# A change to a kernel

A Trainium2 kernel in raw Bass. Each change is traced through the code before it is run; then its result is given, and at the end why.

## The inputs

From the reference program:

~~~python
kernel_name = 'mk_gnn_preln_d4_gnn_r8_a6dd3f'
~~~

The reference program's inputs, by name, type and shape:

~~~text
x: float32 [6250, 64]
src: int32 [200000]
dst: int32 [200000]
edge_attr_16: float32 [200000, 16]
edge_attr_32: float32 [200000, 32]
L0_gnn_W_msg: float32 [2, 144, 128]
L0_gnn_b_msg: float32 [2, 128]
L0_gnn_W_ih: float32 [2, 192, 128]
L0_gnn_W_hh: float32 [2, 192, 64]
L0_gnn_b_ih: float32 [2, 192]
L0_gnn_b_hh: float32 [2, 192]
L1_gnn_W1: float32 [64, 128]
L1_gnn_b1: float32 [128]
L1_gnn_W2: float32 [128, 64]
L1_gnn_b2: float32 [64]
L2_gnn_W_l: float32 [64, 64]
L2_gnn_b_l: float32 [64]
L2_gnn_W_r: float32 [64, 64]
L2_gnn_W_e: float32 [16, 64]
L2_gnn_b_e: float32 [64]
L3_gnn_W1: float32 [64, 160]
L3_gnn_b1: float32 [64]
L3_gnn_W2: float32 [64, 64]
L3_gnn_b2: float32 [64]
L3_gnn_w_ih: float32 [192, 64]
L3_gnn_w_hh: float32 [192, 64]
L3_gnn_b_ih: float32 [192]
L3_gnn_b_hh: float32 [192]
~~~

## The kernel

This version passes the check below. Parts that the changes do not touch are left out, as marked.

~~~python
import concourse.bass as bass
from concourse import mybir
from contextlib import ExitStack
P = 128
N = 6250
E = 200000
H = 64
F16, F32 = 16, 32
NT = -(-N // P)
TB = 4
NB = -(-NT // TB)
NTP = NB * TB
CH = -(-E // P)
CHE = CH + 12
CHP = 13 * P
PAD_DST = 8191
GC = 6
TH = 3
GMAX = (CH + GC) * 171 >> 10
NG = -(-CH // GC)
RING = 8
AHEAD = 4
# ... lines 23 to 29 stand in the diff
SC = 6
SMAX = -(-(CH + 1) // (2 * SC))
RAW = 2 * 2 * SC
RBG = 4
RBLK = RBG * RAW
RBMAX = -(-SMAX // RBG)
EPS = 1e-5
DW = 8
WT = P // DW
NW = NT * WT
# ... lines 40 to 42 left out
WC = NT * DW
GW = 3
GF = 4
GS = GF + 2
WARM = 16
NTQ = (NT + 3) // 4
CHB = CH + 5
# ... lines 50 to 54 left out
E16W = F16 + 1
HX = H + 2 + E16W
# ... lines 57 to 60 left out
f16 = mybir.dt.float16
f8 = mybir.dt.float8e4
i32 = mybir.dt.int32
i16 = mybir.dt.int16
# ... lines 65 to 67 left out
AX = mybir.AxisListType.X
ds = bass.ds
def gnn(nc, D, out):
    with ExitStack() as ctx:
        def sb(name, shape, dt=f32):
            return ctx.enter_context(nc.sbuf_tensor(name, shape, dt))
        def ps(name, shape):
            return ctx.enter_context(nc.psum_tensor(name, shape, f32))
        def sem(name):
            return ctx.enter_context(nc.semaphore(name))
        arena = sb("arena", [P, CHE * E16W])
        e16a = arena[:, :].rearrange("p (c f) -> p c f", f=E16W)
# ... lines 80 to 99 left out
        x_flat = x[:, :, :].rearrange("p t f -> p (t f)")
        h = sb("h", [P, NTP, H])
        aux = h
        h_flat = h[:, :, :].rearrange("p t f -> p (t f)")
        deg = sb("deg", [P, NTP])
        mu = sb("mu", [P, NTP])
        rstd = sb("rstd", [P, NTP])
        dinv = sb("dinv", [P, NTP])
        rcnt = sb("rcnt", [P, NTP])
        has = sb("has", [P, NTP])
        src_i = sb("src_i", [P, CHP], i32)
        dst_s = sb("dst_s", [P, CHP], i16)
        late = sb("late", [P, 2 * CHP])
# ... lines 113 to 120 left out
        pcol_i = sb("pcol_i", [P, 1], i32)
        pcol = sb("pcol", [P, 1])
        tbase = sb("tbase", [P, NTP])
        ident = sb("ident", [P, P])
# ... lines 125 to 152 stand in the diff
        vcol_h = sb("vcol_h", [P, 2], bf16)
        itiles = sb("itiles", [P, P, SC], i16)
        rowp = scr[0:1, 0:2 * P].rearrange("o (p a) -> o p a", a=2)
# ... lines 156 to 160 left out
        cand_flat = cand[:, :, :].rearrange("p t f -> p (t f)")
        dif_flat = dif[:, :, :].rearrange("p t f -> p (t f)")
# ... lines 163 to 173 left out
        hi_at = lo_at + GS * GW * P // 2
        HI = GW * WC // 4
# ... lines 176 to 182 stand in the diff
        more_tab = more_row.rearrange("o (t q w) -> o t q w", q=1, w=WT)
        last_rows = scr[:, 0:NT * F16].rearrange("p (t f) -> p t f", f=F16)
        srch = x_flat[:, 0:CHP].bitcast(i32)
        dsub = lokey.bitcast(i32)
        dsub_f = lokey
# ... lines 188 to 208 stand in the diff
            assert lp[0] <= 2 * CHP
            return late[:, lp[0] - width:lp[0]]
        def late_part3(n, f):
            return late_part(n * f).rearrange("p (n f) -> p n f", f=f)
        def parts3(a):
# ... lines 214 to 220 stand in the diff
            assert edge_used[0] <= 3 * CHP
            return scr[:, edge_used[0] - width:edge_used[0]]
        grow = edge_part(RING * GC * H).rearrange("p (r n f) -> p r n f", r=RING, f=H)
# ... lines 224 to 227 left out
        def net_part():
            net_used[0] += DEEP * GC * P // 2
            assert net_used[0] <= TC
            return arena[:, net_used[0] - DEEP * GC * P // 2:net_used[0]]
        masks = net_part().bitcast(bf16).rearrange("p (q d j) -> p q d j", q=DEEP, j=GC)
# ... lines 233 to 246 stand in the diff
        hT_odd = late[0:HX, 0:TB * P]
        rz = late_part3(TB, 2 * H)
# ... lines 249 to 255 left out
        ps_m = ps_back[:, 1, :]
        ps_acc = ps_back[:, 2, :]
        ps_z = [ps_zz[:, 0, :], ps_zz[:, 1, :]]
        ps_g_odd = ps_zz[:, :, :].rearrange("p b (c f) -> p (b c) f", f=256)
        ps_g = ps("ps_g", [P, TB, 256])
        ps_d = ps_g[:, :, :].rearrange("p (b c) f -> p b (c f)", b=2)
        ps_pq = ps_acc[:, :].rearrange("p (n f) -> p n f", f=2 * H)
        edge_z = [z[:, :, 0:2 * 3 * H].rearrange("p b (c k f) -> p b c k f", c=2, k=3) for z in (ps_front, ps_back)]
        bank_w = [ps_z[0], ps_z[1], ps_t, ps_a]
# ... lines 265 to 267 left out
        a_dram = nc.dram_tensor("a_dram", (NT, P, TC // 4), f32).ap()
        low_dram = nc.dram_tensor("low_dram", (CHP * P,), bf16).ap()
# ... lines 270 to 276 stand in the diff
        s_zero = sem("s_zero")
        s_bnd = sem("s_bnd")
        s_bndf = sem("s_bndf")
        s_tab = sem("s_tab")
        s_wsem = sem("s_wsem")
        s_keys = sem("s_keys")
        s_woh = [sem(f"s_woh{i}") for i in range(GS)]
        s_win = sem("s_win")
        s_winf = [sem(f"s_winf{i}") for i in range(GF)]
        s_at = [sem("s_at0"), sem("s_at1")]
        s_ast = [sem("s_ast0"), sem("s_ast1")]
        s_atf = [sem("s_atf0"), sem("s_atf1")]
        s_build = sem("s_build")
        s_al = [sem(f"s_al{j}") for j in range(4)]
        s_alf = [sem(f"s_alf{j}") for j in range(4)]
        s_or = sem("s_or")
        s_d = sem("s_d")
        s_df = sem("s_df")
# ... lines 295 to 299 left out
        s_v = sem("s_v")
        s_pool = sem("s_pool")
        s_sq = sem("s_sq")
        s_sqd = sem("s_sqd")
        s_oh = sem("s_oh")
# ... lines 305 to 322 stand in the diff
        s_hrdy = sem("s_hrdy")
        s_tw = sem("s_tw")
        s_twd = sem("s_twd")
        s_idx = sem("s_idx")
        s_g = [sem(f"s_g{j}") for j in range(GC)]
        s_gf = [sem(f"s_gf{b}") for b in range(TH)]
        s_acc = sem("s_acc")
        s_accf = sem("s_accf")
# ... lines 331 to 336 left out
        s_ge = sem("s_ge")
        s_rows = sem("s_rows")
# ... lines 339 to 359 left out
        s_gtf = sem("s_gtf")
        s_rz = sem("s_rz")
        s_rzf = sem("s_rzf")
# ... lines 363 to 365 left out
        s_qf = sem("s_qf")
# ... lines 367 to 370 left out
        def upper(a):
            return a.bitcast(bf16).rearrange("p n (f w) -> p n f w", w=2)[:, :, :, 1]
        def bc(ap2, n):
            return ap2.unsqueeze(2).broadcast_to([ap2.shape[0], ap2.shape[1], n])
        def first_chunk(eng, lo, g, size=GC, last=CH + GC - 1):
# ... lines 376 to 382 stand in the diff
            vals = [nc.s_assert_within(r, *lim[first + k // 4], skip_runtime_bounds_check_because="the counts bound it")
                    for k, r in enumerate(vals)]
            return [vals[m::4] for m in range(4)]
        def all_visits(eng, first, last, visit):
            for n, regs in enumerate(visits(eng, 0, first, last)):
                visit(n, n, *regs)
            with eng.Fori(1, NV // 4 - 1) as i:
                for m, regs in enumerate(visits(eng, i, first, last)):
                    visit(None, m, *regs)
            for n0 in (NV // 4 * 4 - 4, NV // 4 * 4):
                for m, regs in enumerate(visits(eng, n0 // 4, first, last)):
                    if n0 + m < NV:
                        visit(n0 + m, m, *regs)
        def load_runs(eng, words, lims):
            _, vals = nc.values_load_multi_w_load_instructions(
# ... lines 398 to 402 left out
        def load_range(eng, t, which=(0, 1)):
            lim = [(0, CH - 1), (1, GMAX), (0, NT * GMAX), (1, SMAX), (1, RBMAX), (1, RBG), (0, CH - 1), (1, RBMAX)]
            k0, k1 = which[0], which[-1] + 1
            _, vals = nc.values_load_multi_w_load_instructions(
                tile_tab[0:1, ds(t, 1), k0:k1].rearrange("o w a -> o (w a)"), engines=[eng.engine],
                min_val=0, max_val=NT * GMAX, skip_runtime_bounds_check_because="chunk numbers and counts")
            return [nc.s_assert_within(vals[k - k0], *lim[k], skip_runtime_bounds_check_because="the search bounds it")
                    for k in which]
# ... lines 411 to 415 left out
        SPLIT = [(0, 13), (13, 26), (26, 39), (39, NT)]
# ... lines 417 to 420 left out
        def _(sp):
# ... lines 422 to 478 left out
            for t0, t1 in PT_SPLIT:
                sp.wait_ge(s_pt, 1)
                sp.sem_inc(s_pt, -1)
                sp.dma_start(rows[:, t0:t1, :], pair[:, t0:t1, H:]).then_inc(s_tw, 16)
# ... lines 483 to 485 left out
            def group(g, r, landed):
                if isinstance(g, int) and not AHEAD <= g < NG - RING + AHEAD:
                    pass
                else:
                    done = sp.value_load(group_tab[0:1, ds(g - AHEAD, 1)], min_val=1, max_val=NV)
                    sp.wait_ge(s_done, done)
                    sp.sem_inc(s_free, 1)
                sp.wait_ge(s_row[r], landed)
                sp.sem_inc(s_land, 1)
# ... lines 495 to 506 left out
        @block.gpsimd
# ... lines 508 to 517 stand in the diff
            pool.wait_ge(s_pool, 1)
            pool.sem_inc(s_pool, -1)
            pool.affine_select(out=ident[:, :], in_=ident[:, :], compare_op=ALU.not_equal, fill=1.0,
                               base=0, pattern=[[-1, P]], channel_multiplier=1)
            pool.memset(ident_h[:, :], 0.0).then_inc(s_pool, 1)
            pool.wait_ge(s_pool, 1)
# ... lines 524 to 551 stand in the diff
                pool.indirect_dma_start(last_rows[:, t, :], None, D["e16"],
                                        bass.IndirectOffsetOnAxis(ap=last_i[:, t:t + 1], axis=0)).then_inc(s_lg, 16)
            pool.wait_ge(s_lg, 16 * NT)
            pool.sem_inc(s_lgd, 1)
            def spread():
                pool.wait_ge(s_twd, 1)
                pool.sem_inc(s_twd, -1)
                with pool.Fori(0, NT) as t:
                    lo, ng = load_range(pool, t)
                    with pool.Fori(0, ng) as g:
                        c = first_chunk(pool, lo, g)
                        for b in range(TH):
                            pool.wait_ge(s_gf[b], 1)
                            pool.sem_inc(s_gf[b], -1)
                            pool.tensor_copy(idx_st[:, 2 * b:2 * b + 2], src_i[:, ds(c + 2 * b, 2)]).then_inc(s_idx, 1)
                            pool.wait_ge(s_idx, 1)
                            pool.sem_inc(s_idx, -1)
                            for j in (2 * b, 2 * b + 1):
                                pool.indirect_dma_start(
                                    gath[:, j, :], None, table,
                                    bass.IndirectOffsetOnAxis(ap=idx_st[:, j:j + 1], axis=0)).then_inc(s_g[j], 16)
# ... lines 573 to 575 left out
            def after(ins):
                ins.then_inc(s_pool, 1)
# ... lines 578 to 614 left out
        def _(act):
# ... lines 616 to 655 left out
            def split(parts, rows, rest, scale=1.0):
                for i in range(len(SPLIT)):
                    t0, t1 = SPLIT[i]
# ... lines 659 to 661 left out
                    act.activation(parts[:, t0:t1, 0:H], rows[:, t0:t1, :], ACT.Copy, scale=scale).then_inc(s_sp2, 1)
# ... lines 663 to 668 left out
            act.preload_act_table(ACT.Copy)
# ... lines 670 to 697 stand in the diff
                act.copy(W[f"w_i{k}"][:, :], bank_c[k][:, 256:256 + 3 * H])
                act.copy(W[f"w_h{k}"][:, :], bank_c[k][0:HX, 0:256]).then_inc(s_wcd, 1)
# ... lines 700 to 706 left out
            def tile_keys(before, b):
                lo, n = load_range(act, before, (6, 7))
# ... lines 709 to 712 left out
                act.drain().then_inc(s_keys, 1)
            def build_tile(b):
                act.wait_ge(s_atf[b], 1)
                act.sem_inc(s_atf[b], -1)
                for w in range(WT):
                    act.wait_ge(s_win, 1)
                    act.sem_inc(s_win, -1)
                    act.sem_inc(s_woh[w % GF], 1)
                    act.activation(amat[b][:, :, w * DW:(w + 1) * DW],
                                   bank_w[w % GF][:, 0:WC].rearrange("p (s d) -> p s d", d=DW), ACT.Copy,
                                   scale=1.0 / SCALE, saturate=False).then_inc(s_winf[w % GF], 1)
# ... lines 724 to 791 left out
            def visit(n, m, c):
                act.wait_ge(s_y, 1)
                act.sem_inc(s_y, -1)
                act.activation(msg[:, m, :, 0, :], msg[:, m, :, 2, :], ACT.Relu).then_inc(s_r1, 1)
                if n is None or n + DEEP < NV:
                    edge_rows(c, m)
# ... lines 798 to 802 left out
        def _(pe):
# ... lines 804 to 846 left out
                def visit(n, m, t):
                    if n is None or n + 2 < NV:
                        new(t, (m + 2) % DEEP)
                    seg(m)
# ... lines 851 to 982 left out
            def build_tile(t, dense=False):
                if True:
                    for k in range(WT):
# ... lines 986 to 989 left out
                        pe.wait_ge(s_winf[i], 1)
                        pe.sem_inc(s_winf[i], -1)
# ... lines 992 to 999 left out
                        with pe.If(more):
                            with pe.Fori(0, more):
                                for u in (GF, GF + 1) if dense else (rest,):
# ... lines 1003 to 1006 left out
                                    m.then_inc(s_woh[u], 1)
                        product(i, GW - 1, stop=True).then_inc(s_win, 1)
            pe.wait_ge(s_cst, 1)
            for k in range(13):
                pe.wait_ge(s_bnd, k + 1)
                for a in range(2):
                    for half in range(2):
                        m = pe.matmul(bank_w[2 * a + half][0:1, 0:NW // 2], vcol_h[:, 0:1],
# ... lines 1015 to 1057 stand in the diff
                pe.matmul(bank_c[k][0:HX, 0:3 * H], W[f"w_x{k}"][:, :], W[f"w_i{k}"][:, :], start=False, stop=True)
                pe.matmul(bank_c[k][:, 256:256 + 3 * H], W[f"w_a{k}"][:, :], W[f"w_i{k}"][:, :], start=True,
                          stop=True).then_inc(s_wc, 1)
            pe.wait_ge(s_wcd, 3)
            pe.sem_inc(s_wcd, -3)
            pe.wait_ge(s_build, 1)
            pe.sem_inc(s_build, -1)
            with pe.Fori(0, DENSE) as t:
# ... lines 1066 to 1070 left out
            for b in range(NB):
# ... lines 1072 to 1074 left out
                for j in range(TB):
                    last = pe.transpose((ps_m, ps_acc)[b % 2][0:H, j * P:(j + 1) * P], aux[:, b * TB + j, :], ident[:, :])
                last.then_inc(s_tp, 1)
# ... lines 1078 to 1088 stand in the diff
            pe.wait_ge(s_or, 1)
            pe.sem_inc(s_or, -1)
            pe.matmul(ps_m[0:1, 0:1], ones_c[:, :], lohi[:, 7:8], start=True, stop=True).then_inc(s_flag1, 1)
# ... lines 1092 to 1115 left out
        def _(v):
            def link(ins):
                ins.then_inc(s_v, 1)
                v.wait_ge(s_v, 1)
                v.sem_inc(s_v, -1)
# ... lines 1121 to 1177 left out
                def relative(c, t, n2):
                    return v.tensor_scalar(drel[:, n2, :], dst_s[:, ds(c, GC)], tbase[:, ds(t, 1)], None, ALU.subtract)
# ... lines 1180 to 1185 left out
                def summed(m):
                    v.wait_ge(s_sg, 1)
                    v.sem_inc(s_sg, -1)
                    return v.tensor_reduce(red[:, m % 2, :], ps_d[:, m % 2, 0:3 * H].rearrange("p (k f) -> p f k", k=3),
                                           AX, ALU.add)
# ... lines 1191 to 1194 left out
                    def has(k):
                        return n is None or 0 <= n + k < NV
# ... lines 1197 to 1205 left out
                    def linked(links):
                        v.wait_ge(s_v, links)
                        v.sem_inc(s_v, -links)
# ... lines 1209 to 1373 left out
            def split(parts, rows, rest, scale=1.0):
                v.sem_inc(s_sp1, 1)
                for t0, t1 in SPLIT:
                    v.wait_ge(s_sp2, 1)
                    v.sem_inc(s_sp2, -1)
                    v.scalar_tensor_tensor(out=rest[:, t0:t1, :], in0=rows[:, t0:t1, :], scalar=scale,
                                           in1=parts[:, t0:t1, 0:H], op0=ALU.mult, op1=ALU.subtract).then_inc(s_sp1, 1)
                for t0, t1 in SPLIT:
                    v.wait_ge(s_sp2, 1)
                    v.sem_inc(s_sp2, -1)
                    v.tensor_tensor(rest[:, t0:t1, :], rest[:, t0:t1, :], parts[:, t0:t1, H:2 * H],
                                    ALU.subtract).then_inc(s_sp1, 1)
# ... lines 1386 to 1388 left out
            def visit_table():
                v.wait_ge(s_rows, 1)
                v.sem_inc(s_rows, -1)
                tiles, back = ps_d[0:1, 0, 0:VW], ps_d[0:1, 1, 0:VW]
                def field(k, b0=0, b1=VB):
                    return visit_tab[:, b0:b1, k, :]
                def at(row, first, b0=0, b1=VB):
                    return row[:, first + 4 * b0:first + 4 * b1].rearrange("o (b w) -> o b w", w=4)
                link(v.tensor_tensor(row_g, iota_h[0:1, 0:VW], back, ALU.subtract))
# ... lines 1398 to 1407 stand in the diff
                v.wait_ge(s_dl, 16)
                link(v.tensor_scalar(low_i, low_i, P - 1, None, ALU.bitwise_and))
                link(v.tensor_copy(low_b, low_i))
                v.sem_inc(s_low, 1)
# ... lines 1412 to 1418 stand in the diff
                    v.sem_inc(s_d, -1)
                    link(v.tensor_tensor(ored, ored, amat[b].rearrange("p s d -> p (s d)").bitcast(i32),
                                         ALU.bitwise_or))
                    v.sem_inc(s_alf[b], 1)
                    link(v.tensor_reduce(pair[:, ds(t, 1), 0:H],
                                         ps_z[b % 2][:, 0:3 * H].rearrange("p (k f) -> p f k", k=3), AX, ALU.add))
                    v.sem_inc(s_df, 1)
# ... lines 1426 to 1429 left out
            def build_tile(t, dense=False):
                v.wait_ge(s_keys, 1)
                v.sem_inc(s_keys, -1)
                at = nc.s_assert_within(v.snap((t & 1) * CHP), 0, CHP, skip_runtime_bounds_check_because="one of two buffers")
                for k in range(WT):
# ... lines 1435 to 1437 left out
                    i, rest, lo, more = k % GF, GF + k % 2, runs[k], runs[WT + k]
                    def group(c, u):
                        v.wait_ge(s_woh[u], 1)
                        v.sem_inc(s_woh[u], -1)
                        v.tensor_tensor(oh_lo[u].rearrange("p j (s a) -> p j s a", a=2),
                                        iota_w[:, k, :, :].unsqueeze(1).broadcast_to([P, GW, P // 2, 2]),
                                        keys[:, ds(c + at, GW), :].unsqueeze(2).broadcast_to([P, GW, P // 2, 2]),
                                        ALU.is_equal)
                        v.tensor_tensor(oh_hi_i[u],
                                        src_hot[:, ds(c, GW), :].unsqueeze(3).broadcast_to([P, GW, NT, 2]),
                                        dst_word[:, ds(c, GW), :].unsqueeze(2).broadcast_to([P, GW, NT, 2]),
                                        ALU.mult).then_inc(s_wsem, 1)
# ... lines 1450 to 1457 left out
            v.wait_ge(s_cst, 1)
# ... lines 1459 to 1465 left out
            for k in range(13):
                if k >= 8:
                    v.wait_ge(s_bndf, k - 7)
                v.tensor_scalar(bounds[k % 8 * 2], edges, mm13[:, 1, k:k + 1], None, ALU.is_gt)
                v.tensor_scalar(bounds[k % 8 * 2 + 1], edges, mm13[:, 0, k:k + 1], None, ALU.is_ge).then_inc(s_bnd, 1)
# ... lines 1471 to 1492 stand in the diff
            for half in range(2):
                cols = slice(half * (NW // 2), (half + 1) * (NW // 2))
# ... lines 1495 to 1522 left out
            v.tensor_copy(tile_tab[:, 1:NT + 1, 2], rowf[:, 3, 0:NT])
# ... lines 1524 to 1531 stand in the diff
                link(v.tensor_scalar(rowi[:, 3, :], rowi[:, 2, :], 14, None, ALU.arith_shift_right))
                link(v.tensor_copy(to, rowi[:, 3, :]))
            here, last, ahead = rowg[:, 1, 0:P], rowg[:, 3, 1:], rowg[:, 3, 0:P]
# ... lines 1535 to 1549 left out
            link(v.tensor_tensor(end_row, end_row, first_row, ALU.subtract))
            link(v.tensor_scalar(end_row, end_row, 1.0, -1.0, ALU.max, ALU.add))
# ... lines 1552 to 1625 stand in the diff
            v.sem_inc(s_sqd, -1)
# ... lines 1627 to 1633 stand in the diff
            v.sem_inc(s_last, 1)
            v.tensor_scalar(dsub, dst_i, 3, 26, ALU.bitwise_and, ALU.logical_shift_left)
# ... lines 1636 to 1650 left out
            for k in range(NTQ):
                last = v.scalar_tensor_tensor(out=src_words[:, :, k], in0=srch[:, 0:CHB], scalar=float(k), in1=src_byte,
# ... lines 1653 to 1744 left out
    I = {k: np.asarray(a) for k, a in inputs.items()}
# ... lines 1746 to 1798 left out
~~~

## The check

Each version is built for the chip and then run in the instruction-level simulator with its race detector on. The run must end, and the outputs must be finite and agree with the reference within bounds. A version can fail by a data race, a semaphore race, a deadlock, NaN or inf, wrong values, a read of memory that it has not written, or a refusal by the build. The simulator fills memory that was never written with NaN and refuses most reads of bytes that still belong to an earlier tile.

## Change 1, to the kernel above

~~~diff
--- before.py
+++ after.py
@@ -23,7 +23,7 @@
 DEEP = 4
 PAD_C = NG * GC
 NV = NG - 1 + NT
-VW = 320
+VW = 316
 VB = VW // 4 - 1
 GL = NG + 3
 FAR = 4096.0
@@ -125,28 +125,30 @@
         ident_h = sb("ident_h", [P, P], bf16)
         ones_c = sb("ones_c", [P, 1])
         zrow_h = sb("zrow_h", [1, WC], bf16)
-        zeros = sb("zeros", [P, RBLK])
-        pwf = sb("pwf", [P, 2])
-        pw = sb("pw", [P, 2], bf16)
-        pw_i = sb("pw_i", [P, 4], i32)
         W = {k: sb("sb_" + k, list(a.shape)) for k, a in D.items() if k[0] == "w"}
         scr = sb("scr", [P, 3 * CHP])
         hsp = [a.bitcast(bf16).rearrange("p (t f) -> p t f", f=3 * H) for a in (scr[:, 0:NT * 3 * H // 2], hsp_odd)]
-        raw = scr[:, 0:2 * CHP]
         cidx_i = scr[:, 0:CHP].bitcast(i32)
         cidx = scr[:, 2 * CHP:3 * CHP]
         mm13 = sb("mm13", [P, 2, 13])
         mu4 = sb("mu4", [P, TB])
         rstd4 = sb("rstd4", [P, TB])
         lohi = sb("lohi", [P, 8])
-        onehot = sb("onehot", [P, GC, P], bf16)
-        stat_w = sb("stat_w", [P, VW * 5 + GL])
+        stat_w = sb("stat_w", [P, 2 * NW])
         eparts = stat_w[:, 0:6 * SC * E16W].rearrange("p (b k j f) -> p b k j f", b=2, k=3, j=SC)
         eparts_h = stat_w[:, 0:6 * SC * E16W].bitcast(bf16).rearrange(
             "p (b k j f w) -> p b k j f w", b=2, k=3, j=SC, w=2)[:, :, :, :, :, 1]
         otile = stat_w[:, 6 * SC * E16W:6 * SC * E16W + P * SC].bitcast(bf16).rearrange("p (b d j) -> p b d j", b=2, j=SC)
-        visit_tab = stat_w[0:1, 0:VW * 5].bitcast(i32).rearrange("o (b a w) -> o b a w", a=5, w=4)
-        group_tab = stat_w[0:1, VW * 5:VW * 5 + GL].bitcast(i32)
+        vis_w = sb("vis_w", [1, VW * 6 + GL])
+        visit_tab = vis_w[:, 0:VW * 6].bitcast(i32).rearrange("o (b a w) -> o b a w", a=6, w=4)
+        group_tab = vis_w[:, VW * 6:VW * 6 + GL].bitcast(i32)
+        red = stat_w[:, 0:2 * H].rearrange("p (b f) -> p b f", b=2)
+        onehot_at = 2 * H
+        itile_at = onehot_at + GC * P // 2
+        idx_at = itile_at + P // 2
+        onehot = stat_w[:, onehot_at:itile_at].bitcast(bf16).rearrange("p (j d) -> p j d", j=GC)
+        itile = stat_w[:, itile_at:idx_at].bitcast(i16)
+        idx_st = stat_w[:, idx_at:idx_at + GC].bitcast(i32)
         ge_visit = stat_w[:, 0:VW // 2].bitcast(bf16)
         ge_here = stat_w[:, VW // 2:VW].bitcast(bf16)
         vcol = sb("vcol", [P, 4])
@@ -176,7 +178,7 @@
         iota_w = scr[:, iota_at:lo_at].bitcast(f16).rearrange("p (w s a) -> p w s a", w=WT, a=2)
         oh_lo = [scr[:, lo_at + u * GW * P // 2:lo_at + (u + 1) * GW * P // 2].bitcast(bf16).rearrange(
             "p (j s) -> p j s", j=GW) for u in range(GS)]
-        hi_words = [stat_w[:, VW + u * HI:VW + (u + 1) * HI] for u in range(GS - 1)] + [scr[:, hi_at:hi_at + HI]]
+        hi_words = [stat_w[:, u * HI:(u + 1) * HI] for u in range(GS - 1)] + [scr[:, hi_at:hi_at + HI]]
         oh_hi_i = [a.bitcast(i32).rearrange("p (j s k) -> p j s k", j=GW, k=2) for a in hi_words]
         oh_hi = [a.bitcast(f8).rearrange("p (j c) -> p j c", j=GW) for a in hi_words]
         more_row = scr[0:1, NT * F16:NT * F16 + NW].bitcast(i32)
@@ -188,21 +190,16 @@
         dsel = dst_word[:, :, 0].bitcast(i32)
         bound_words = [a[:, k * (NW // 2):(k + 1) * (NW // 2)] for a, n in ((scr, 8), (stat_w, 4), (late, 4)) for k in range(n)]
         bounds = [a.bitcast(bf16) for a in bound_words]
-        edges = x_flat[:, NT * RBLK // 2:NT * RBLK // 2 + NW // 2].bitcast(f16)
+        edges = x_flat[:, NT * 3 * E16W:NT * 3 * E16W + NW // 2].bitcast(f16)
         first_row = late[0:1, 0:NW]
         end_row = late[0:1, NW:2 * NW]
-        rkey_i = cand_flat[:, 0:RBLK].bitcast(i32)
-        rkey = cand_flat[:, RBLK:2 * RBLK]
-        rsel = dif_flat[:, 0:RBLK]
-        rexp = dif_flat[:, RBLK:2 * RBLK]
-        rmax = sb("rmax", [P, 2])
-        raw0 = x_flat[:, 0:NT * RBLK // 2].bitcast(bf16)
-        base = sb("base", [P, NT])
-        rall = [arena[:, 8192 + k * NT * RBLK:8192 + (k + 1) * NT * RBLK].rearrange("p (t k) -> p t k", k=RBLK)
-                for k in range(2)]
-        last_f = sb("last_f", [P, NTP])
-        cidx0 = sb("cidx0", [P, RBMAX])
-        last_i = sb("last_i", [P, NTP], i32)
+        sums_w = x_flat[:, 0:NT * 3 * E16W]
+        sums3 = sums_w.rearrange("p (t f) -> p t f", f=3 * E16W)
+        ones_sq = cand_flat[:, 0:P]
+        later = cand_flat[:, P:2 * P]
+        zeros = dif_flat[:, 2 * NTP:3 * NTP]
+        last_f = dif_flat[:, 0:NTP]
+        last_i = dif_flat[:, NTP:2 * NTP].bitcast(i32)
         lp = [0]
         def late_part(width):
             lp[0] += width
@@ -214,7 +211,7 @@
             return a.bitcast(bf16).rearrange("p (n f) -> p n f", f=3 * H)
         low_b = late_part(CHP // 2).bitcast(bf16)
         low_i = late[:, CHP // 2:CHP // 2 + CHP].bitcast(i32)
-        row_g = late[0:1, CHP // 2 + CHP:CHP // 2 + CHP + VW]
+        row_g = scr[0:1, 16 * P:16 * P + VW]
         edge_used = [0]
         def edge_part(width):
             edge_used[0] += width
@@ -233,14 +230,11 @@
         onehotT = net_part().bitcast(bf16).rearrange("p (q e) -> p q e", q=DEEP)
         dst_rows = net_part().bitcast(bf16).rearrange("p (q e) -> p q e", q=DEEP)
         e32t = net_part()[0:2 * F32, :].rearrange("p (q e) -> p q e", q=DEEP)
-        drel = sb("drel", [P, 2, GC], i16)
-        red = sb("red", [P, 2, H])
-        itile = sb("itile", [P, P], i16)
+        drel = sb("drel", [P, 4, GC], i16)
         gath_w = late_part(GC * 3 * H // 2)
         gath = parts3(gath_w)
         qblk = gath_w[:, 0:TB * H].rearrange("p (n f) -> p n f", f=H)
         qsp = hsp[1]
-        idx_st = sb("idx_st", [P, GC], i32)
         hstage = late_part3(TB, HX)
         hT = late_part(TB * P)[0:HX, :]
         uT_odd = aT
@@ -270,7 +264,9 @@
         s_x = sem("s_x")
         s_load = sem("s_load")
         s_cst = sem("s_cst")
-        s_cst2 = sem("s_cst2")
+        s_cum = sem("s_cum")
+        s_ones = sem("s_ones")
+        s_cumd = sem("s_cumd")
         s_mm = sem("s_mm")
         s_dst = sem("s_dst")
         s_edge = sem("s_edge")
@@ -305,18 +301,11 @@
         s_ohT = sem("s_ohT")
         s_seg = [sem(f"s_seg{b}") for b in range(TH)]
         s_e16 = sem("s_e16")
-        s_raw = sem("s_raw")
-        s_rawf = [sem(f"s_rawf{b}") for b in range(2)]
         s_e3 = sem("s_e3")
         s_e3f = sem("s_e3f")
         s_e1 = sem("s_e1")
         s_e1f = sem("s_e1f")
-        s_ohf = [sem(f"s_ohf{b}") for b in range(2)]
-        s_rawc = sem("s_rawc")
-        s_rawz = sem("s_rawz")
-        s_raw0 = sem("s_raw0")
         s_st = sem("s_st")
-        s_stf = [sem("s_stf0"), sem("s_stf1")]
         s_last = sem("s_last")
         s_lg = sem("s_lg")
         s_lgd = sem("s_lgd")
@@ -376,7 +365,7 @@
             return nc.s_assert_within(eng.snap(lo + g * size), 0, last, skip_runtime_bounds_check_because=
                                       "the last group starts at or below this chunk")
         def visits(eng, block, first, last):
-            lim = [(1, NG), (0, PAD_C), (0, NT - 1), (0, NT - 1), (0, PAD_C)]
+            lim = [(1, NG), (0, PAD_C), (0, NT - 1), (0, NT - 1), (0, PAD_C), (0, PAD_C)]
             _, vals = nc.values_load_multi_w_load_instructions(
                 visit_tab[0:1, ds(block, 1), first:last, :].rearrange("o b a w -> o (b a w)"), engines=[eng.engine],
                 min_val=0, max_val=PAD_C, skip_runtime_bounds_check_because="groups, chunks and tiles of the visits")
@@ -508,10 +497,8 @@
         def _(pool):
             pool.memset(vcol_h[:, 0:1], 1.0)
             pool.iota(pcol_i[:, :], [[0, 1]], base=0, channel_multiplier=1)
-            pool.iota(cidx_i, [[1, CHP]], base=1, channel_multiplier=0)
-            pool.iota(rkey_i.rearrange("p (k o) -> p k o", o=2), [[P, RBLK // 2], [0, 2]], base=1,
-                      channel_multiplier=0).then_inc(s_cst, 1)
-            for s in (s_gtf, s_rzf, *s_rawf, *s_ohf, *s_stf, s_accf, s_df, *s_gf, *s_seg, *s_woh, *s_winf, *s_atf, *s_alf, s_qf):
+            pool.iota(cidx_i, [[1, CHP]], base=1, channel_multiplier=0).then_inc(s_cst, 1)
+            for s in (s_gtf, s_rzf, s_accf, s_df, *s_gf, *s_seg, *s_woh, *s_winf, *s_atf, *s_alf, s_qf):
                 pool.sem_inc(s, 1)
             pool.sem_inc(s_df, 1)
             pool.memset(ident[:, :], 0.0).then_inc(s_pool, 1)
@@ -524,28 +511,32 @@
             pool.sem_inc(s_pool, -1)
             pool.affine_select(out=ident_h[:, :], in_=ident_h[:, :], compare_op=ALU.not_equal, fill=1.0,
                                base=0, pattern=[[-1, P]], channel_multiplier=1)
+            pool.memset(later[:, :], 0.0).then_inc(s_pool, 1)
+            pool.wait_ge(s_pool, 1)
+            pool.sem_inc(s_pool, -1)
+            pool.affine_select(out=later[:, :], in_=later[:, :], compare_op=ALU.is_ge, fill=-1.0,
+                               base=0, pattern=[[1, P]], channel_multiplier=-1)
+            pool.memset(ones_sq[:, :], 1.0)
             pool.memset(zeros[:, :], 0.0)
             pool.memset(zrow_h[:, :], 0.0)
-            pool.memset(ones_c[:, :], 1.0)
+            pool.memset(ones_c[:, :], 1.0).then_inc(s_ones, 1)
             pool.memset(flag[:, :], 0)
             pool.memset(aux[:, :, :], 0.0)
-            pool.memset(raw0, 0.0).then_inc(s_zero, 1)
+            pool.memset(sums_w, 0.0).then_inc(s_zero, 1)
             pool.wait_ge(s_tab, 1)
             pool.sem_inc(s_tab, -1)
             pool.wait_ge(s_e16, 16)
-            with pool.Fori(0, NT) as t:
-                lo, _, _, ng = load_range(pool, t, (0, 1, 2, 3))
-                with pool.Fori(0, ng) as g:
-                    c = first_chunk(pool, lo, g, 2 * SC, CH - 1)
-                    for b in range(2):
-                        features = e16a[:, ds(c + b * SC, SC), :]
-                        pool.wait_ge(s_e3f, 1)
-                        pool.sem_inc(s_e3f, -1)
-                        pool.tensor_tensor(eparts[:, b, 1, :, :], features, upper(features), ALU.subtract).then_inc(s_pool, 1)
-                        pool.wait_ge(s_pool, 1)
-                        pool.sem_inc(s_pool, -1)
-                        pool.tensor_tensor(eparts[:, b, 2, :, :], eparts[:, b, 1, :, :], eparts_h[:, b, 1, :, :],
-                                           ALU.subtract).then_inc(s_e3, 1)
+            def residues(n, m, c):
+                b = m % 2
+                features = e16a[:, ds(c, SC), :]
+                pool.wait_ge(s_e3f, 1)
+                pool.sem_inc(s_e3f, -1)
+                pool.tensor_tensor(eparts[:, b, 1, :, :], features, upper(features), ALU.subtract).then_inc(s_pool, 1)
+                pool.wait_ge(s_pool, 1)
+                pool.sem_inc(s_pool, -1)
+                pool.tensor_tensor(eparts[:, b, 2, :, :], eparts[:, b, 1, :, :], eparts_h[:, b, 1, :, :],
+                                   ALU.subtract).then_inc(s_e3, 1)
+            all_visits(pool, 5, 6, residues)
             pool.wait_ge(s_last, 1)
             pool.sem_inc(s_last, -1)
             for t in range(NT):
@@ -670,28 +661,11 @@
             act.wait_ge(s_tab, 1)
             act.sem_inc(s_tab, -1)
             act.wait_ge(s_e16, 16)
-            with act.Fori(0, NT) as t:
-                lo, _, _, ng, nr, n0 = load_range(act, t, (0, 1, 2, 3, 4, 5))
-                def columns(g, to, at):
-                    c = first_chunk(act, lo, g, 2 * SC, CH - 1)
-                    for b in range(2):
-                        act.wait_ge(s_e1f, 1)
-                        act.sem_inc(s_e1f, -1)
-                        act.copy(eparts[:, b, 0, :, :], e16a[:, ds(c + b * SC, SC), :]).then_inc(s_e1, 1)
-                    for b in range(2):
-                        act.wait_ge(s_raw, 1)
-                        act.sem_inc(s_raw, -1)
-                        act.copy(to[:, ds(at + b * (RAW // 2), RAW // 2)],
-                                 ps_z[b][:, 0:RAW // 2]).then_inc(s_rawf[b], 1)
-                with act.Fori(0, n0) as g:
-                    columns(g, raw0, t * RBLK + g * RAW)
-                with act.If(act.snap(nr - 1)):
-                    act.wait_ge(s_rawz, 1)
-                    act.sem_inc(s_rawz, -1)
-                    with act.Fori(RBG, ng) as g:
-                        columns(g, raw, g * RAW)
-                    act.drain().then_inc(s_rawc, 1)
-            act.drain().then_inc(s_raw0, 1)
+            def features(n, m, c):
+                act.wait_ge(s_e1f, 1)
+                act.sem_inc(s_e1f, -1)
+                act.copy(eparts[:, m % 2, 0, :, :], e16a[:, ds(c, SC), :]).then_inc(s_e1, 1)
+            all_visits(act, 5, 6, features)
             for k in range(3):
                 act.wait_ge(s_wc, 1)
                 act.sem_inc(s_wc, -1)
@@ -1015,43 +989,41 @@
                                       bounds[k % 8 * 2 + a][:, half * (NW // 2):(half + 1) * (NW // 2)],
                                       start=k == 0, stop=k == 12)
                 m.then_inc(s_bndf, 1)
-            pe.wait_ge(s_cst2, 1)
-            pe.sem_inc(s_cst2, -1)
-            pe.wait_ge(s_tab, 1)
-            pe.sem_inc(s_tab, -1)
+            pe.wait_ge(s_ones, 1)
+            pe.sem_inc(s_ones, -1)
             pe.wait_ge(s_vt, 1)
             pe.sem_inc(s_vt, -1)
             for k in range(3):
                 m = pe.matmul(ps_acc[:, k:k + 1], rowg[:, k, 0:P].rearrange("o p -> o p"), ones_c[0:1, 0:1], start=True, stop=True)
             m.then_inc(s_cols, 1)
+            pe.wait_ge(s_ge, 1)
+            pe.sem_inc(s_ge, -1)
+            pe.matmul(ps_d[0:1, 0, 0:VW], vcol_h[:, 0:1], ge_visit, start=True, stop=True)
+            pe.matmul(ps_d[0:1, 1, 0:VW], vcol_h[:, 1:2], ge_visit, start=True, stop=True)
+            pe.matmul(ps_m[0:1, 0:GL], vcol_h[:, 1:2], ge_here[:, 0:GL], start=True, stop=True).then_inc(s_rows, 1)
+            pe.wait_ge(s_tab, 1)
+            pe.sem_inc(s_tab, -1)
             pe.wait_ge(s_e16, 16)
-            def stats_tile(t, i):
-                (ng,) = load_range(pe, t, (3,))
-                sums = ps_d[:, i, 0:3 * E16W]
-                pe.wait_ge(s_stf[i], 1)
-                pe.sem_inc(s_stf[i], -1)
-                pe.matmul(sums, zrow_h[0:1, 0:P], zrow_h[0:1, 0:3 * E16W], start=True, stop=False)
-                with pe.Fori(0, ng):
-                    for b in range(2):
-                        pe.wait_ge(s_rawf[b], 1)
-                        pe.sem_inc(s_rawf[b], -1)
-                        pe.wait_ge(s_oh, 1)
-                        pe.sem_inc(s_oh, -1)
-                        for j in range(SC):
-                            m = pe.matmul(ps_z[b][:, 2 * j:2 * j + 2], otile[:, b, :, j], pw[:, :], start=True, stop=True)
-                        m.then_inc(s_raw, 1)
-                        pe.wait_ge(s_e1, 1)
-                        pe.sem_inc(s_e1, -1)
-                        pe.wait_ge(s_e3, 1)
-                        pe.sem_inc(s_e3, -1)
-                        for j in range(SC):
-                            m = pe.matmul(sums, otile[:, b, :, j], eparts_h[:, b, :, j, :], start=False, stop=False)
-                        m.then_inc(s_ohf[b], 1)
-                pe.matmul(sums, zrow_h[0:1, 0:P], zrow_h[0:1, 0:3 * E16W], start=False, stop=True).then_inc(s_st, 1)
-            with pe.Fori(0, NT // 2) as i:
-                stats_tile(i * 2, 0)
-                stats_tile(i * 2 + 1, 1)
-            stats_tile(NT - 1, 0)
+            def feature_sums(m):
+                pe.wait_ge(s_e1, 1)
+                pe.sem_inc(s_e1, -1)
+                pe.wait_ge(s_e3, 1)
+                pe.sem_inc(s_e3, -1)
+                pe.wait_ge(s_oh, 1)
+                pe.sem_inc(s_oh, -1)
+                for j in range(SC):
+                    last = pe.matmul(bank_w[m][:, 0:3 * E16W], otile[:, m % 2, :, j], eparts_h[:, m % 2, :, j, :],
+                                     start=j == 0, stop=j == SC - 1)
+                last.then_inc(s_st, 1)
+            with pe.Fori(0, NV // 4):
+                for m in range(4):
+                    feature_sums(m)
+            for m in range(NV % 4):
+                feature_sums(m)
+            pe.wait_ge(s_cum, 1)
+            pe.sem_inc(s_cum, -1)
+            pe.matmul(ps_acc[:, 0:NTP], later[:, :], deg[:, :], start=True, stop=False)
+            pe.matmul(ps_acc[:, 0:NTP], ones_sq[:, :], rstd[:, :], start=False, stop=True).then_inc(s_cumd, 1)
             pe.wait_ge(s_load, 16 * n_load)
             for k in range(3):
                 pe.matmul(bank_c[k][0:HX, 0:256], ident[0:HX, 0:HX], W[f"w_h{k}"][:, :], start=True, stop=False)
@@ -1078,11 +1050,6 @@
             pe.wait_ge(s_hT, 2)
             pe.sem_inc(s_hT, -2)
             pe.sem_inc(s_auxT, 1)
-            pe.wait_ge(s_ge, 1)
-            pe.sem_inc(s_ge, -1)
-            pe.matmul(ps_d[0:1, 0, 0:VW], vcol_h[:, 0:1], ge_visit, start=True, stop=True)
-            pe.matmul(ps_d[0:1, 1, 0:VW], vcol_h[:, 1:2], ge_visit, start=True, stop=True)
-            pe.matmul(ps_m[0:1, 0:GL], vcol_h[:, 1:2], ge_here[:, 0:GL], start=True, stop=True).then_inc(s_rows, 1)
             pe.wait_ge(s_hsp, 1)
             pe.sem_inc(s_hsp, -1)
             dense(0)
@@ -1398,10 +1365,11 @@
                 v.tensor_scalar(field(0), at(row_g, 0), 1.0, float(NG), ALU.add, ALU.min)
                 v.tensor_scalar(field(1), at(row_g, 2), float(GC), float(PAD_C), ALU.mult, ALU.min)
                 v.tensor_scalar(field(4), at(row_g, 4), float(GC), float(PAD_C), ALU.mult, ALU.min)
+                v.tensor_scalar(field(5), at(row_g, 0), float(GC), float(PAD_C), ALU.mult, ALU.min)
                 v.tensor_scalar(field(2), at(tiles, 2), -1.0, None, ALU.add)
                 v.tensor_scalar(field(3, 1), at(tiles, -2, 1), -1.0, None, ALU.add)
                 v.tensor_scalar(visit_tab[:, 0, 3, 2:4], tiles[:, 0:2], -1.0, None, ALU.add)
-                v.tensor_scalar(visit_tab[:, 0, 3, 0:1], row_g[:, 1:2], float(GC), None, ALU.mult)
+                v.tensor_scalar(visit_tab[:, 0, 3, 0:2], row_g[:, 1:3], float(GC), None, ALU.mult)
                 link(v.scalar_tensor_tensor(out=group_tab, in0=iota_h[0:1, 0:GL], scalar=1.0, in1=ps_m[0:1, 0:GL],
                                             op0=ALU.add, op1=ALU.add))
             def low_rows():
@@ -1412,7 +1380,6 @@
                 link(v.memset(hstage[:, :, H:H + 2], 1.0))
             def first_sums():
                 v.sem_inc(s_hsp, 1)
-                visit_table()
                 low_rows()
                 def tile(t, b):
                     v.wait_ge(s_d, 1)
@@ -1471,22 +1438,9 @@
             v.tensor_scalar(iota_h[:, :], cidx[:, 0:WC], -1.0, None, ALU.add)
             v.tensor_scalar(tbase[:, :], cidx[:, 0:NTP], float(P), float(-P), ALU.mult, ALU.add)
             v.tensor_scalar(neg_base[:, :], cidx[:, 0:NTP], float(-WT * P), float(WT * P), ALU.mult, ALU.add)
-            v.tensor_scalar(cidx0[:, :], cidx[:, 0:RBMAX], float(P * 2 * SC * RBG), float(-P * 2 * SC * RBG),
-                            ALU.mult, ALU.add)
             v.tensor_copy(pcol[:, :], pcol_i[:, :])
-            v.tensor_copy(rkey, rkey_i)
             link(v.tensor_copy(itiles[:, :, :], bc(cidx[:, 0:P], SC)))
-            v.tensor_scalar(itiles[:, :, :], itiles[:, :, :], float(-(P + 1)), None, ALU.add)
-            v.tensor_scalar(cidx, cidx, float(P), float(-P), ALU.mult, ALU.add)
-            link(v.tensor_copy(pw_i[:, 0:1], pcol_i[:, :]))
-            link(v.tensor_scalar(pw_i[:, 2:3], pcol_i[:, :], 1, None, ALU.bitwise_and))
-            link(v.tensor_copy(lohi[:, 4:5], pw_i[:, 2:3]))
-            link(v.tensor_scalar(lohi[:, 5:6], pcol[:, :], float(P // 2 - 1), None, ALU.add))
-            link(v.tensor_copy(pw_i[:, 3:4], lohi[:, 5:6]))
-            link(v.tensor_scalar(pw_i[:, 1:2], pw_i[:, 3:4], 23, None, ALU.logical_shift_left))
-            link(v.tensor_tensor(pwf[:, 1:2], pw_i[:, 1:2].bitcast(f32), lohi[:, 4:5], ALU.mult))
-            link(v.tensor_tensor(pwf[:, 0:1], pw_i[:, 1:2].bitcast(f32), pwf[:, 1:2], ALU.subtract))
-            v.tensor_copy(pw[:, :], pwf[:, :]).then_inc(s_cst2, 1)
+            v.tensor_scalar(itiles[:, :, :], itiles[:, :, :], -1.0, None, ALU.add)
             v.wait_ge(s_edge, 32)
             v.tensor_copy(dst_s[:, :], dst_i)
             v.wait_ge(s_bndf, 13)
@@ -1524,8 +1478,6 @@
             v.tensor_copy(tile_tab[:, 0:NT - 1, 6], rowp[:, 1:NT, 0])
             v.tensor_copy(tile_tab[:, 0:NT - 1, 7], rowi[:, 3, 1:NT])
             link(v.tensor_copy(tile_tab[:, 0:NT, 4], rowi[:, 3, 0:NT]))
-            v.wait_ge(s_zero, 1)
-            v.sem_inc(s_tab, 3)
             def sixths(to, of):
                 link(v.tensor_scalar(rowf[:, 2, :], of, float(-(-(1 << 14) // GC)), None, ALU.mult))
                 link(v.tensor_copy(rowi[:, 2, :], rowf[:, 2, :]))
@@ -1552,74 +1504,60 @@
             link(v.tensor_scalar(end_row[:, 0:DENSE * WT], end_row[:, 0:DENSE * WT], 3.0, float(-(-(1 << 14) // 6)),
                                  ALU.add, ALU.mult))
             link(v.tensor_scalar(end_row[:, DENSE * WT:], end_row[:, DENSE * WT:], float(-(-(1 << 14) // 3)), None, ALU.mult))
-            def stats_end(t, i):
-                lo, _, _, _, nr = load_range(v, t, (0, 1, 2, 3, 4))
-                v.wait_ge(s_st, 1)
-                v.sem_inc(s_st, -1)
-                v.tensor_reduce(aux[:, ds(t, 1), 0:E16W], ps_d[:, i, 0:3 * E16W].rearrange("p (k f) -> p f k", k=3),
-                                AX, ALU.add).then_inc(s_stf[i], 1)
-                v.tensor_copy(base[:, ds(t, 1)], cidx[:, ds(lo, 1)])
-                with v.If(v.snap(nr - 1)):
-                    v.wait_ge(s_rawc, 1)
-                    v.sem_inc(s_rawc, -1)
-                    link(v.memset(rmax[:, 0:1], 0.0))
-                    with v.Fori(1, nr) as r:
-                        link(v.tensor_scalar(rkey_i, raw[:, ds(r * RBLK, RBLK)].bitcast(i32), 23, None,
-                                             ALU.logical_shift_right))
-                        link(v.tensor_copy(rexp, rkey_i))
-                        link(v.scalar_tensor_tensor(out=rsel, in0=rexp, scalar=cidx0[:, ds(r, 1)], in1=rkey,
-                                                    op0=ALU.add, op1=ALU.add))
-                        link(v.scalar_tensor_tensor(out=rsel, in0=rexp, scalar=1.0,
-                                                    in1=rsel, op0=ALU.is_ge, op1=ALU.mult))
-                        link(v.reduce_max(rmax[:, 1:2], rsel, AX))
-                        link(v.tensor_tensor(rmax[:, 0:1], rmax[:, 0:1], rmax[:, 1:2], ALU.max))
-                    link(v.tensor_scalar(last_f[:, ds(t, 1)], rmax[:, 0:1], cidx[:, ds(lo, 1)], None, ALU.add))
-            def stats_tile(t, before_it):
-                lo, _, _, ng, nr = load_range(v, t, (0, 1, 2, 3, 4))
-                link(v.tensor_scalar(itiles[:, :, :], itiles[:, :, :], float(P), None, ALU.add))
-                def group(g):
-                    c = first_chunk(v, lo, g, 2 * SC, CH - 1)
-                    for b in range(2):
-                        v.wait_ge(s_ohf[b], 1)
-                        v.sem_inc(s_ohf[b], -1)
-                        v.sem_inc(s_e3f, 1)
-                        v.sem_inc(s_e1f, 1)
-                        v.tensor_tensor(otile[:, b, :, :], dst_s[:, ds(c + b * SC, SC)].unsqueeze(1).broadcast_to([P, P, SC]),
-                                        itiles[:, :, :], ALU.is_equal).then_inc(s_oh, 1)
-                group(0)
-                before_it()
-                with v.If(v.snap(nr - 1)):
-                    with v.Fori(1, nr) as r:
-                        link(v.tensor_copy(raw[:, ds(r * RBLK, RBLK)], zeros[:, :]))
-                    v.sem_inc(s_rawz, 1)
-                with v.If(v.snap(ng - 1)):
-                    with v.Fori(1, ng) as g:
-                        group(g)
             v.wait_ge(s_cols, 1)
             v.sem_inc(s_cols, -1)
-            v.wait_ge(s_e16, 16)
-            stats_tile(0, lambda: None)
-            with v.Fori(0, NT // 2) as i:
-                stats_tile(i * 2 + 1, lambda: stats_end(i * 2, 0))
-                stats_tile(i * 2 + 2, lambda: stats_end(i * 2 + 1, 1))
-            stats_end(NT - 1, 0)
-            v.wait_ge(s_raw0, 1)
-            v.sem_inc(s_raw0, -1)
-            v.tensor_scalar(itiles[:, :, :], itiles[:, :, :], float(-P * (NT - 1)), None, ALU.add)
             link(v.tensor_copy(vcol[:, 0:3], ps_acc[:, 0:3]))
             v.tensor_copy(vcol_h[:, 1:2], vcol[:, 2:3])
             v.tensor_scalar(ge_visit, iota_h[:, 0:VW], vcol[:, 0:1], None, ALU.is_ge)
             v.tensor_scalar(ge_here, iota_h[:, 0:VW], vcol[:, 1:2], None, ALU.is_ge).then_inc(s_ge, 1)
-            link(v.tensor_copy(rall[0], raw0.rearrange("p (t k) -> p t k", k=RBLK)))
-            link(v.tensor_scalar(rall[1].bitcast(i32), rall[0].bitcast(i32), 23, None, ALU.logical_shift_right))
-            link(v.tensor_copy(rall[0], rall[1].bitcast(i32)))
-            link(v.tensor_tensor(rall[1], rall[0], rkey.unsqueeze(1).broadcast_to([P, NT, RBLK]), ALU.add))
-            link(v.scalar_tensor_tensor(out=rall[1], in0=rall[0], scalar=1.0, in1=rall[1], op0=ALU.is_ge, op1=ALU.mult))
-            link(v.reduce_max(rstd[:, 0:NT], rall[1], AX))
-            link(v.tensor_tensor(rstd[:, 0:NT], rstd[:, 0:NT], base[:, :], ALU.add))
-            link(v.tensor_tensor(last_f[:, 0:NT], last_f[:, 0:NT], rstd[:, 0:NT], ALU.max))
-            link(v.tensor_scalar(last_f[:, :], last_f[:, :], float(-(P // 2)), None, ALU.add))
+            visit_table()
+            v.wait_ge(s_zero, 1)
+            v.sem_inc(s_tab, 3)
+            def feature_sums():
+                def relative(c, t, m):
+                    return v.tensor_scalar(drel[:, m, :], dst_s[:, ds(c, GC)], tbase[:, ds(t, 1)], None, ALU.subtract)
+                def summed(t, m):
+                    sums = sums3[:, ds(t, 1), :].rearrange("p t f -> p (t f)")
+                    return v.tensor_tensor(sums, sums, bank_w[m][:, 0:3 * E16W], ALU.add)
+                def multiplied():
+                    v.wait_ge(s_st, 1)
+                    v.sem_inc(s_st, -1)
+                    v.sem_inc(s_e3f, 1)
+                    v.sem_inc(s_e1f, 1)
+                def linked(links):
+                    v.wait_ge(s_v, links)
+                    v.sem_inc(s_v, -links)
+                def visit(n, m, c2, t2, before):
+                    def has(k):
+                        return n is None or 0 <= n + k < NV
+                    links = has(-3) + (has(-1) and has(1))
+                    if links:
+                        linked(links)
+                    if has(-2):
+                        multiplied()
+                    v.tensor_tensor(otile[:, m % 2, :, :], drel[:, m, :].unsqueeze(1).broadcast_to([P, P, GC]),
+                                    itiles[:, :, :], ALU.is_equal).then_inc(s_oh, 1)
+                    if has(-2):
+                        summed(before, (m + 2) % 4).then_inc(s_v, 1)
+                    if has(2):
+                        relative(c2, t2, (m + 2) % 4).then_inc(s_v, 1)
+                v.sem_inc(s_e3f, 2)
+                v.sem_inc(s_e1f, 2)
+                t1 = v.value_load(visit_tab[0:1, 0:1, 3, 3:4].rearrange("o b w -> o (b w)"), min_val=0, max_val=NT - 1)
+                c1 = v.value_load(visit_tab[0:1, 0:1, 3, 0:1].rearrange("o b w -> o (b w)"), min_val=0, max_val=PAD_C)
+                link(v.tensor_copy(drel[:, 0, :], dst_s[:, 0:GC]))
+                link(relative(c1, t1, 1))
+                all_visits(v, 1, 4, visit)
+                linked(1)
+                for k in (NV - 2, NV - 1):
+                    before = visits(v, (k + 2) // 4, 1, 4)[(k + 2) % 4][2]
+                    multiplied()
+                    link(summed(before, k % 4))
+            v.wait_ge(s_e16, 16)
+            feature_sums()
+            link(v.tensor_reduce(aux[:, 0:NT, 0:E16W], sums_w.rearrange("p (t k f) -> p t f k", k=3, f=E16W), AX, ALU.add))
             link(v.tensor_copy(deg[:, :], aux[:, :, F16]))
+            v.tensor_tensor_scan(rstd[:, :], deg[:, :], zeros[:, :], 0.0, ALU.add, ALU.add).then_inc(s_cum, 1)
             link(v.tensor_scalar(dinv[:, :], deg[:, :], 1.0, None, ALU.add))
             v.reciprocal(dinv[:, :], dinv[:, :]).then_inc(s_sq, 1)
             v.wait_ge(s_sqd, 1)
@@ -1627,7 +1565,9 @@
             link(v.tensor_scalar(rcnt[:, :], deg[:, :], 1.0, None, ALU.max))
             link(v.reciprocal(rcnt[:, :], rcnt[:, :]))
             link(v.tensor_scalar(has[:, :], deg[:, :], 1.0, None, ALU.min))
-            link(v.memset(last_f[:, NT:], 0.0))
+            v.wait_ge(s_cumd, 1)
+            v.sem_inc(s_cumd, -1)
+            link(v.tensor_scalar(last_f[:, :], ps_acc[:, 0:NTP], -1.0, None, ALU.add))
             link(v.tensor_tensor(last_f[:, :], last_f[:, :], has[:, :], ALU.mult))
             link(v.tensor_scalar(last_f[:, :], last_f[:, :], 0.0, float(E - 1), ALU.max, ALU.min))
             link(v.tensor_copy(last_i[:, :], last_f[:, :]))
~~~

### Trace

1. The hunks in order.
   - Constants: VW 320 to 316, so VB is 78.
   - Buffers: several are removed. `stat_w` becomes 2*NW words, `vis_w` is new, and `red`, `onehot`, `itile`, `idx_st` become views of `stat_w`.
   - `hi_words` start at `stat_w` word 0 and `edges` moves in `x_flat`. `sums_w`, `ones_sq`, `later`, `zeros`, `last_f`, `last_i` are views, `row_g` moves to `scr`, and `drel` gets 4 slots.
   - Semaphores: `s_cum`, `s_ones`, `s_cumd` are added; `s_cst2` and the raw, ohf and stf groups go.
   - `visits` gets a sixth limit.
   - Pool, Act, PE and Vector: statistics per tile become statistics per visit. `visit_table` moves earlier, and the last edge comes from a prefix sum.

2. Constants. NT=49, NTP=52, CH=1563, CHE=1575, CHP=1664, NG=261, NV=309, GL=264, NW=784, HI=294. Visits use blocks 0 to 77, since 308//4=77, and VB=78 fills exactly those. `at(row_g, 4)` ends at 4+312=316, which is inside VW. `at(tiles, -2, 1)` covers 2 to 310. `vis_w` has 316*6/24=79 blocks. Closed.

3. Is each table word read also written? Fields 0, 1, 2, 4 and 5 cover blocks 0..77. Field 3 covers 1..77, and in block 0 words 2:4 come from `tiles[:, 0:2]`. Words 0:2 come from `row_g[:, 1:3]`, which closes the otherwise unwritten word 1 that `visits(eng, 0, 1, 4)` loads. Word 0 is the chunk of visit 1 (`c1`) and word 3 is its tile (`t1`). Those are right.

4. `stat_w` sizes, out of 1568 words. `eparts` takes 612, `otile` ends at 1380, five `hi_words` end at 1470, and four bound words end at 1568. `red` is 0:128, `onehot` 128:512, `itile` 512:576, `idx_st` 576:582. `idx_st` is written in `spread` after `s_twd`. The line that fills `itile` is left out, so whether it precedes the clobbering phases is not decidable here. No printed line writes it early.

5. Start order. PE waits `s_ones`, `s_vt`, gives `s_cols`, waits `s_ge`, gives `s_rows`, then waits `s_tab`. Vector waits `s_cols`, writes `ge_visit`, gives `s_ge`, waits `s_rows` in `visit_table`, waits `s_zero`, then adds 3 to `s_tab`. Pool reaches `s_zero` before waiting on `s_tab`. There is no cycle. `ones_c` used to be covered by the later `s_tab`; now `then_inc(s_ones, 1)` sits on its own memset.

6. Can Act overwrite `ge_visit` through `eparts` while PE reads it? Act waits for `s_tab`, given after `s_rows`. Closed. `ps_d` and `ps_m` are read by Vector before the last `link` of `visit_table`, and PE's next work also waits for `s_tab`.

7. `row_g` sits at `scr` words 2048:2364 of partition 0. The widths of `rowf`, `rowi`, `rowg` are left out. PE has finished reading `rowg` by `s_cols` in any case, and the printed `more_row` ends at 784+784=1568. `first_row` and `end_row` in `late` are no longer touched by `row_g`.

8. Visit pipeline, `s_v` counts.
   - Visit 0: links 0, and it issues `relative` for 2.
   - Visit 1: links 1; visit 2: links 1, and it also issues `summed` of 0.
   - Visit 3 and the `None` visits: links 2, matching two increments.
   - Visit 307 takes 2 and issues only `summed`.
   - Visit 308 takes 1 and issues one, and the final `linked(1)` takes it.
   - Every count balances.

9. Buffers. `otile[n%2]` is rewritten after `multiplied()` for visit n-2. Act and Pool receive credits 2 at the start and one per `multiplied()`, so `eparts[n%2]` is rewritten only after PE finished n-2. Credits total 2+309=311 against 309 uses. Two remain on `s_e1f` and `s_e3f`; no later printed wait takes them. PE, Act, Pool and Vector all run 309 visits: PE does 77*4+1.

10. Banks. PE writes `bank_w[n%4]` only after `s_oh` of visit n. That instruction is issued after `linked` waited for the `summed` of n-3, so `summed` of n-4 is complete. Vector reads bank (n-2)%4 while PE may write n%4. PE cannot go to n+1 (nor n+2, same bank as n-2) before the next one-hots, which follow that read. Adds to the same tile are separated by `linked`, so the stale same-engine read the Trainium skill describes in the Vector engine page does not occur.

11. Values. `itiles` is now d+1-1=d. The old loop ended at d-128+49*128-48*128=d too, so later readers see the same. `drel` subtracts `tbase`=128t. Visit 0 copies chunks 0:6 for tile 0. The last visit's chunk is (308-48)*6=1560, covering 1560..1565, inside CHE and CHP. The bound 1566+6=1572 is also inside CHE. The fill of the arena pad is left out; the old groups of 12 could also read past chunk 1562.

12. Sums. 49*51=2499 words of `x_flat` are zeroed before `s_zero`, and `edges` starts at 2499. `srch` reuses the words after the linked reduction into `aux`. The reduction view (t k f) to t f k matches bank columns k*17+f. `summed` has one PSUM input, as the Trainium skill's PSUM page requires.

13. Last edge. The scan gives the inclusive sum over tiles per partition, and `ones_sq` sums it over partitions. `later` keeps 0 where m-k>=0 and has -1 where k>m. The matmul therefore removes the degrees of higher partitions in the same tile, and minus 1 gives the last index of sorted edges. The integers stay at or below 200000, exact in fp32. `deg` is linked before the scan, the scan carries `s_cum`, and `rstd` is not rewritten before `s_cumd`. Padding tiles have degree 0 and `has` zeroes them.

14. Could the following `bank_c` matmuls hit `ps_acc` while Vector reads it? The definition of `bank_c` is left out. In the passing order Vector read `vcol` from `ps_acc` after the statistics with nothing ordering it against these same matmuls, so `bank_c` must avoid that bank. The banks of `bank_w` are all read before `s_cum`.

15. `cand_flat` now needs 256 words where 192 were used, and `dif_flat` 156. Their definitions are left out; TB*H=256 would fit exactly. `last_i` must survive until the gathers finish. No printed line writes `dif` in that span, though many lines there are hidden.

16. Pool. `later` is memset, waited through `s_pool`, then selected, so the cores are ordered. The removed `s_cst2` has no remaining wait. The raw waits are gone on both sides.

17. Space. `vis_w` costs 8640 bytes. The removals save about 4.7 KB, so growth is about 4 KB; the total cannot be formed from the printed lines.

18. Weighing. No printed line yields a fault. What remains is the hidden `itile` fill, the lifetime of `dif`, and space. The riskiest new access is Vector's PSUM read of `bank_w` against PE's reuse four visits later, closed by `linked(links)` before the one-hot that carries `s_oh`. The forecast is that the version passes.

Verdict before the run: it passes the check (chance of passing: 77 in 100).

### Result

The version passed the check. It also gave the right result on a Trainium2 chip.

## Why change 1 passed

A near version failed with a data race:

~~~text
PsumBankConflict: PSUM bank conflict (core 0): DVE READ(ps_g) and the earlier PE WRITE(ps_g) both use PSUM bank 6, partitions 0-31, and nothing orders them: the earlier instruction is PE instruction #70 and engine DVE is only synchronized with PE instructions through #64.
Prior Instruction I-8394 :  PE Matmult out=[dt.float32@ps_g_set+256:[[1024, 128], [1, 51]]] in=[dt.bfloat16@stat_w_set+783:[[3136, 128], [204, 3], [2, 17]], dt.bfloat16@stat_w_set+1997:[[3136, 128], [6, 128]]] start_tensor_calc=False stop_tensor_calc=True tile_size=(128, 128) tile_position=(0, 0)  update:S[s_st]++1
[cut]
~~~

From that version to this one:

~~~diff
--- before.py
+++ after.py
@@ -1013,5 +1013,5 @@
                 pe.sem_inc(s_oh, -1)
                 for j in range(SC):
-                    last = pe.matmul(ps_g[:, m, 0:3 * E16W], otile[:, m % 2, :, j], eparts_h[:, m % 2, :, j, :],
+                    last = pe.matmul(bank_w[m][:, 0:3 * E16W], otile[:, m % 2, :, j], eparts_h[:, m % 2, :, j, :],
                                      start=j == 0, stop=j == SC - 1)
                 last.then_inc(s_st, 1)
@@ -1021,4 +1021,8 @@
             for m in range(NV % 4):
                 feature_sums(m)
+            pe.wait_ge(s_cum, 1)
+            pe.sem_inc(s_cum, -1)
+            pe.matmul(ps_acc[:, 0:NTP], later[:, :], deg[:, :], start=True, stop=False)
+            pe.matmul(ps_acc[:, 0:NTP], ones_sq[:, :], rstd[:, :], start=False, stop=True).then_inc(s_cumd, 1)
             pe.wait_ge(s_load, 16 * n_load)
             for k in range(3):
@@ -1027,8 +1031,4 @@
                 pe.matmul(bank_c[k][:, 256:256 + 3 * H], W[f"w_a{k}"][:, :], W[f"w_i{k}"][:, :], start=True,
                           stop=True).then_inc(s_wc, 1)
-            pe.wait_ge(s_cum, 1)
-            pe.sem_inc(s_cum, -1)
-            pe.matmul(ps_acc[:, 0:NTP], later[:, :], deg[:, :], start=True, stop=False)
-            pe.matmul(ps_acc[:, 0:NTP], ones_sq[:, :], rstd[:, :], start=False, stop=True).then_inc(s_cumd, 1)
             pe.wait_ge(s_wcd, 3)
             pe.sem_inc(s_wcd, -3)
@@ -1519,5 +1519,5 @@
                 def summed(t, m):
                     sums = sums3[:, ds(t, 1), :].rearrange("p t f -> p (t f)")
-                    return v.tensor_tensor(sums, sums, ps_g[:, m, 0:3 * E16W], ALU.add)
+                    return v.tensor_tensor(sums, sums, bank_w[m][:, 0:3 * E16W], ALU.add)
                 def multiplied():
                     v.wait_ge(s_st, 1)
~~~

The easiest place to break is Vector's PSUM read in `summed` beside PE's next visit. For visit n Vector issues the one-hot with `s_oh`, then reads the sums of n-2. PE may meanwhile write n-1 or n.

The near version used `ps_g[:, m, 0:3 * E16W]`. `ps_g` is `[P, TB, 256]` in fp32, so a slot is 1024 bytes and slots 0 and 1 share a 2 KiB bank. The message shows PE #70 writing `ps_g_set+256`, slot 1, in bank 6. Vector was synchronized only through #64. With six matmuls a visit, #64 likely ends visit 0 and the read is slot 0. Disjoint columns do not help: the message and the Trainium skill's PSUM page both go by bank and quadrant.

This version uses `bank_w[m]` on both sides. `ps_z[0]` and `ps_z[1]` are the two slices `ps_zz[:, 0, :]` and `ps_zz[:, 1, :]`; the shape of `ps_zz` and the definitions of `ps_t` and `ps_a` are in left-out lines, and the clean race check supports the separation of all four. The diff also moves the `s_cum` wait ahead of the `bank_c` matmuls, so these start only after Vector has read every `bank_w` sum; the message does not concern that move. Visits n-1 and n then miss the bank of n-2. Reuse comes at n+2. Before the one-hot of n+1, `linked(links)` waits for the `summed` of n-2, so PE cannot get there early.

The trace in hindsight. The forecast was right. Step 10 decided it: it traced the read of n-2 against PE and found the `linked` wait. It never checked that each `bank_w` slot is its own bank, the very point the near version broke. Step 7 is false in "are no longer touched by `row_g`": the old `row_g` began at `late` word 832+1664=2496, while `end_row` ends at 1568, so they never overlapped. Steps 4, 7, 11, 14, 15 and 17 rested on left-out lines (`itile` fill, row buffer widths, arena pad, `bank_c`, `cand` and `dif`, total space). The pass settles that the build fits and, in the simulator, that no checked race or wrong value results; the chip run separately gave the right result.

To carry over. When a double-buffered or four-slot PSUM accumulator is pipelined between PE and Vector, convert the slot stride to bytes and check that slots in flight together lie in different 2 KiB banks, as well as checking the wait that guards reuse of the same slot.
